# First-layer source-row loading: one tile in some groups moves from the Pool gathers to single-row loads on the SP queue, with the table stores rescheduled among them

A Trainium2 kernel in raw Bass, reviewed for correctness before it was run.

## The reference

~~~python
import numpy as np
import jax
import jax.numpy as jnp
def _softmax(x, axis=-1):
    return jax.nn.softmax(x, axis=axis)
def _gelu(x):
    return jax.nn.gelu(x, approximate=True)
def _silu(x):
    return jax.nn.silu(x)
def _sigmoid(x):
    return jax.nn.sigmoid(x)
def _layernorm(x, axis=-1, eps=1e-05):
    m = jnp.mean(x, axis=axis, keepdims=True)
    v = jnp.var(x, axis=axis, keepdims=True)
    return (x - m) / jnp.sqrt(v + eps)
def _scatter_add(tgt, idx, src, axis=0):
    return tgt.at[idx].add(src)
def _segment_sum(src, seg, n):
    return jax.ops.segment_sum(src, seg, n)
kernel_name = 'mk_gnn_resnorm_d2_gnn_r8_7e9587'
def setup_inputs(seed: int=0):
    np.random.seed(seed)
    _w = jnp.asarray
    def _rec_inputs():
        import jax
        import jax.numpy as jnp
        _gk = jax.random.key(seed)
        x = -0.0001006 + 1 * jax.random.normal(jax.random.fold_in(_gk, 1), (12500, 96), jnp.float32)
        _s = jax.random.randint(jax.random.fold_in(_gk, 2), (100000,), 0, 12500, jnp.int32)
        _d = jax.random.randint(jax.random.fold_in(_gk, 3), (100000,), 0, 12500, jnp.int32)
        _loop = jnp.arange(12500, dtype=jnp.int32)
        src = jnp.concatenate([_s, _d, _loop])
        dst = jnp.concatenate([_d, _s, _loop])
        _o = jnp.argsort(dst, stable=True)
        src = src[_o]
        dst = dst[_o]
        edge_attr_96 = 5.93493e-05 + 1.00006 * jax.random.normal(jax.random.fold_in(_gk, 12), (212500, 96), jnp.float32)
        return (x, src, dst, edge_attr_96)
    x, src, dst, edge_attr_96 = _rec_inputs()
    def _L0_gnn_setup():
        import jax, jax.numpy as jnp
        import numpy as np
        EPS = 1e-07
        BETA = 1.0
        key = jax.random.key(seed)
        k1, k2, k3, k4 = jax.random.split(key, 4)
        N, E, D_IN, D_OUT = (6250, 100000, 96, 96)
        feat = jax.random.normal(k1, (N, D_IN), dtype=jnp.float32)
        src = jax.random.randint(k2, (E,), 0, N, dtype=jnp.int32)
        dst = jax.random.randint(k3, (E,), 0, N, dtype=jnp.int32)
        W = jax.random.normal(k4, (D_IN, D_OUT), dtype=jnp.float32) / np.sqrt(D_IN)
        b = jnp.zeros((D_OUT,), dtype=jnp.float32)
        return {'feat': feat, 'src': src, 'dst': dst, 'W': W, 'b': b}
    _L0_gnn_all = _L0_gnn_setup()
    _L0_gnn_in = {k: v for k, v in _L0_gnn_all.items() if k in ('W', 'b')}
    del _L0_gnn_all
    def _L1_gnn_setup():
        import jax, jax.numpy as jnp
        import numpy as np
        N_NODES = 6250
        N_EDGES = 100000
        IN_DIM = 96
        NUM_HEADS = 8
        HEAD_DIM = IN_DIM // NUM_HEADS
        key = jax.random.key(seed)
        ks = jax.random.split(key, 11)
        s = 1.0 / np.sqrt(IN_DIM)
        return {'x': jax.random.normal(ks[0], (N_NODES, IN_DIM), dtype=jnp.float32), 'edge_index': jax.random.randint(ks[1], (2, N_EDGES), 0, N_NODES, dtype=jnp.int64), 'edge_attr': jax.random.normal(ks[2], (N_EDGES, IN_DIM), dtype=jnp.float32), 'Wq': jax.random.normal(ks[3], (IN_DIM, IN_DIM), dtype=jnp.float32) * s, 'bq': jax.random.normal(ks[4], (IN_DIM,), dtype=jnp.float32) * s, 'Wk': jax.random.normal(ks[5], (IN_DIM, IN_DIM), dtype=jnp.float32) * s, 'bk': jax.random.normal(ks[6], (IN_DIM,), dtype=jnp.float32) * s, 'We': jax.random.normal(ks[7], (IN_DIM, IN_DIM), dtype=jnp.float32) * s, 'be': jax.random.normal(ks[8], (IN_DIM,), dtype=jnp.float32) * s, 'Wv': jax.random.normal(ks[9], (IN_DIM, IN_DIM), dtype=jnp.float32) * s, 'bv': jax.random.normal(ks[10], (IN_DIM,), dtype=jnp.float32) * s}
    _L1_gnn_all = _L1_gnn_setup()
    _L1_gnn_in = {k: v for k, v in _L1_gnn_all.items() if k in ('Wq', 'bq', 'Wk', 'bk', 'We', 'be', 'Wv', 'bv')}
    del _L1_gnn_all
    return {'x': x, 'src': src, 'dst': dst, 'edge_attr_96': edge_attr_96, 'L0_gnn_W': _L0_gnn_in['W'], 'L0_gnn_b': _L0_gnn_in['b'], 'L1_gnn_Wq': _L1_gnn_in['Wq'], 'L1_gnn_bq': _L1_gnn_in['bq'], 'L1_gnn_Wk': _L1_gnn_in['Wk'], 'L1_gnn_bk': _L1_gnn_in['bk'], 'L1_gnn_We': _L1_gnn_in['We'], 'L1_gnn_be': _L1_gnn_in['be'], 'L1_gnn_Wv': _L1_gnn_in['Wv'], 'L1_gnn_bv': _L1_gnn_in['bv']}
def reference(x, src, dst, edge_attr_96, L0_gnn_W, L0_gnn_b, L1_gnn_Wq, L1_gnn_bq, L1_gnn_Wk, L1_gnn_bk, L1_gnn_We, L1_gnn_be, L1_gnn_Wv, L1_gnn_bv):
    import jax
    import jax.numpy as jnp
    def _L0_gnn_ref(feat, src, dst, W, b):
        import jax, jax.numpy as jnp
        import numpy as np
        EPS = 1e-07
        BETA = 1.0
        N = feat.shape[0]
        m = jax.nn.relu(feat[src]) + EPS
        logits = BETA * m
        seg_max = jax.ops.segment_max(logits, dst, num_segments=N)
        ex = jnp.exp(logits - seg_max[dst])
        denom = jax.ops.segment_sum(ex, dst, num_segments=N)
        a = ex / denom[dst]
        msg = jax.ops.segment_sum(a * m, dst, num_segments=N)
        feats = feat + msg
        return feats @ W + b
    def _L1_gnn_ref(x, edge_index, edge_attr, Wq, bq, Wk, bk, We, be, Wv, bv):
        import jax, jax.numpy as jnp
        import numpy as np
        N_NODES = 6250
        N_EDGES = 100000
        IN_DIM = 96
        NUM_HEADS = 8
        HEAD_DIM = IN_DIM // NUM_HEADS
        N = x.shape[0]
        H, D = (NUM_HEADS, HEAD_DIM)
        Q_h = (x @ Wq + bq).reshape(N, H, D)
        K_h = (x @ Wk + bk).reshape(N, H, D)
        V_h = (x @ Wv + bv).reshape(N, H, D)
        E = (edge_attr @ We + be).reshape(-1, H, D)
        src_idx = edge_index[0]
        dst_idx = edge_index[1]
        src = K_h[src_idx]
        dest = Q_h[dst_idx]
        score = src * dest / jnp.sqrt(jnp.asarray(D, x.dtype))
        score = score * E
        score = jnp.exp(jnp.clip(score.sum(-1, keepdims=True), -5.0, 5.0))
        msg = V_h[src_idx] * score
        wV = jax.ops.segment_sum(msg, dst_idx, num_segments=N)
        Z = jax.ops.segment_sum(score, dst_idx, num_segments=N)
        h_out = wV / (Z + 1e-06)
        return h_out.reshape(N, H * D)
    edge_index = jnp.stack([src, dst])
    x = _layernorm(x + _L0_gnn_ref(x, src, dst, L0_gnn_W, L0_gnn_b), axis=-1)
    x = _layernorm(x + _L1_gnn_ref(x, edge_index, edge_attr_96, L1_gnn_Wq, L1_gnn_bq, L1_gnn_Wk, L1_gnn_bk, L1_gnn_We, L1_gnn_be, L1_gnn_Wv, L1_gnn_bv), axis=-1)
    return x
_drawn_inputs = setup_inputs
def setup_inputs(seed=0):
    import zlib
    import numpy as np
    out = dict(_drawn_inputs(seed))
    spreads = {'L0_gnn_b': (0.0, 0.1)}
    factors = {}
    for name, (base, spread) in spreads.items():
        noise = np.random.default_rng([zlib.crc32(name.encode()), seed]).standard_normal(out[name].shape)
        drawn = base * np.exp(spread * noise) if base else spread * noise
        out[name] = jnp.asarray(drawn.astype(out[name].dtype))
    for name, factor in factors.items():
        out[name] = (out[name] * factor).astype(out[name].dtype)
    return out
~~~

## The kernel before

This version passed the check below.

Parts that the change does not touch are left out, as marked.

~~~python
from contextlib import ExitStack
import concourse.bass as bass
from concourse import mybir
from concourse.alu_op_type import AluOpType as ALU
FP32 = mybir.dt.float32
I32 = mybir.dt.int32
ACT = mybir.ActivationFunctionType
AX = mybir.AxisListType
DVE_ENGINE = mybir.EngineType.DVE
PE_ENGINE = mybir.EngineType.PE
POOL_ENGINE = mybir.EngineType.Pool
ACT_ENGINE = mybir.EngineType.Activation
SP_ENGINE = mybir.EngineType.SP
P = 128
NODES, EDGES, D, HEADS = 12500, 212500, 96, 8
HD = D // HEADS
NT = -(-NODES // P)
ET = -(-EDGES // P)
G = 4
NG = -(-ET // G)
TAIL_ROWS = -(-(EDGES - (ET - 1) * P) // 32) * 32
WIN = 64
CT = 4
CN = CT * P
NC = -(-NT // CT)
PER = -(-(CN * EDGES) // (NODES * G * P))
LAG = 4
RINGC = 4
RN = RINGC * CN
SW = RN + WIN
SLOTS = RINGC * CT
W0 = 2 * D
R0 = 8
R1 = 6
RO = 4
RE = 4
QA = 3
XP = 7
XN = NT // XP
W1 = D + HEADS
TINY = 1e-37
LIMIT = 64.0
EPS_MSG, EPS_LN, EPS_Z, CLIP = 1e-7, 1e-5, 1e-6, 5.0
def tiles_of_group(g):
    return min(G, ET - g * G)
def tiles_of_chunk(c):
    return min(CT, NT - c * CT)
def last_group(c):
    return min(PER * (c + 1) + LAG, NG - 1)
def build(nc, x, src_pt, dst_pt, first, ids, edge_t, w0, wqkv, we, out):
    ctx = ExitStack()
    with ctx:
        def sb(name, shape, dt=FP32):
            return ctx.enter_context(nc.sbuf_tensor(name, shape, dt))
        def ps(name, shape, dt=FP32):
            return ctx.enter_context(nc.psum_tensor(name, shape, dt))
        def sem(name):
            return ctx.enter_context(nc.semaphore(name))
        query = nc.dram_tensor("query", (NT * P + P, D), FP32, kind="Internal").ap()
        key_value = nc.dram_tensor("key_value", (NT * P, 2 * D), FP32, kind="Internal").ap()
        state0 = nc.dram_tensor("state0", (NT * P, 3 * D), FP32, kind="Internal").ap()
        state1 = nc.dram_tensor("state1", (NT * P, W1), FP32, kind="Internal").ap()
        projection = nc.dram_tensor("projection", (P, D), FP32, kind="Internal").ap()
        x1 = sb("x1", [P, NT, D])
        sums0 = sb("sums0", [P, SLOTS * W0])
        sums1 = sb("sums1", [W1, SW])
        rows = sb("rows", [P, R1, G, 2 * D])
        src_i = sb("src_i", [P, NG * G], I32)
        rel = sb("rel", [P, NG, G])
        lane = sb("lane", [P, NG, G])
        base = sb("base", [P, NG], I32)
        slot = sb("slot", [1, NG], I32)
        halves = sb("halves", [1, NG, 2], I32)
        done_to = sb("done_to", [P, (NG // PER + 2) * PER], I32)
        ahead = sb("ahead", [P, NG])
        ex = sb("ex", [P, 2, G, 2 * D])
        onehot = sb("onehot", [P, RO, G, P])
        onehot_t = sb("onehot_t", [P, 2, 2, P])
        ea = sb("ea", [D + 1, RE, G, P])
        qw = sb("qw", [P, RE, 2 * D])
        prod = sb("prod", [P, 2, G, D])
        score = sb("score", [P, 2, G, HEADS])
        vals = sb("vals", [P, 2, G, W1])
        merged = sb("merged", [P, CT, D])
        mt = sb("mt", [D + 1, CN])
        x1t = sb("x1t", [D + 1, CN])
        qkv = sb("qkv", [P, 2, CT, 3 * D])
        ys = sb("ys", [P, CT, D])
        outs = sb("outs", [P, 2, CT, D])
        bn = sb("bn", [P, CT, 6])
        mv = sb("mv", [P, CT, 2])
        inv = sb("inv", [P, CT])
        std = sb("std", [P, CT])
        zr = sb("zr", [P, CT, HEADS])
        iota_i = sb("iota_i", [P, P], I32)
        iota_w = sb("iota_w", [P, P])
        ident = sb("ident", [P, P])
# ... lines 98 to 106 left out
        gneg = sb("gneg", [P, 1])
        flag = sb("flag", [1, 1], I32)
        xr = rows[:, :, :, :].rearrange("p a b c -> p (a b c)")[:, 0:R0 * G * D].rearrange(
            "p (a b c) -> p a b c", b=G, c=D)
        dst_i = qkv[:, :, :, :].rearrange("p a b c -> p (a b c)")[:, 0:NG * G].bitcast(I32)
        line = qkv[0:1, :, :, :].rearrange("p a b c -> p (a b c)")
        e_ids = line[:, 0:2 * P].bitcast(I32)
        e_state, e_row, e_diff, e_query, e_proj, e_prod = (
            line[:, lo * D:hi * D] for lo, hi in ((3, 6), (6, 8), (8, 10), (10, 11), (11, 12), (12, 13)))
        onehot1 = onehot[:, :, :, :].rearrange("p a b c -> p (a b c)")[:, 0:RO * G * WIN].rearrange(
            "p (a b c) -> p a b c", b=G, c=WIN)
        banks = ps("banks", [P, 8, 512])
        ps_sum0 = [banks[:, b, 0:W0] for b in range(2)]
        ps_mt = banks[0:D, 2, :]
        ps_relu = [banks[:, 6 + b, 0:G * D].rearrange("p (a b) -> p a b", b=D) for b in range(2)]
        ps_y = banks[:, 2, 0:CT * D].rearrange("p (a b) -> p a b", b=D)
        ps_xt = banks[0:D, 3, :]
        ps_qkv = [banks[:, 4 + b, 0:3 * D] for b in range(2)]
        ps_misc = banks[:, 7, :]
        ps_e = [banks[:, b, 0:G * D] for b in range(2)]
        ps_q = [banks[:, 2 + b, 0:G * D] for b in range(2)]
        ps_t = banks[:, 4, 0:2 * P]
        ps_sum1 = [banks[0:W1, 5 + b, 0:WIN] for b in range(2)]
        ps_z = banks[:, 7, 0:CT * W1].rearrange("p (a b) -> p a b", b=W1)
        s_src = [sem(f"s_src{b}") for b in range(2)]
        s_dst = sem("s_dst")
        s_x = [sem(f"s_x{b}") for b in range(XP)]
        s_w = sem("s_w")
        s_const = sem("s_const")
        s_init = sem("s_init")
        s_dve = sem("s_dve")
        s_both = sem("s_both")
        s_flat = sem("s_flat")
        s_top = sem("s_top")
        s_spread = sem("s_spread")
        s_gneg = sem("s_gneg")
        s_flag = sem("s_flag")
        s_wi = sem("s_wi")
        s_row = [sem(f"s_row{r}") for r in range(R0)]
        s_relu = sem("s_relu")
        s_exp = sem("s_exp")
        s_p = sem("s_p")
        s_oh = sem("s_oh")
        s_sum = sem("s_sum")
        s_add = sem("s_add")
        s_zero = sem("s_zero")
        s_back0 = sem("s_back0")
        s_ma = sem("s_ma")
        s_msg = sem("s_msg")
        s_mtr = sem("s_mtr")
        s_mt = sem("s_mt")
        s_yx = sem("s_yx")
        s_y = sem("s_y")
        s_bn = sem("s_bn")
        s_ag = sem("s_ag")
        s_ve = sem("s_ve")
        s_var = sem("s_var")
        s_std = sem("s_std")
        s_norm = sem("s_norm")
        s_xtr = sem("s_xtr")
        s_x1t = sem("s_x1t")
        s_qkv = sem("s_qkv")
        s_ev = sem("s_ev")
        s_kvw = [sem(f"s_kvw{b}") for b in range(2)]
        s_pad = sem("s_pad")
        s_row1 = [sem(f"s_row1_{r}") for r in range(R1)]
        s_ea = [sem(f"s_ea{r}") for r in range(RE)]
        s_qw = [sem(f"s_qw{r}") for r in range(RE)]
# ... lines 175 to 219 left out
        s_pst = sem("s_pst")
        why = "first nodes of the groups are node numbers, and the ring's columns are below its length"
        def irregular(engine, kind):
            engine.wait_ge(s_flag, 1)
            return nc.values_load_multi_w_load_instructions(
                flag[0:1, 0:1], engines=[kind], min_val=0, max_val=1,
                skip_runtime_bounds_check_because="it is 0 or 1")[1][0]
        def group_values(kind, table, g, top):
            n = min(4, NG - g)
            return nc.values_load_multi_w_load_instructions(
                table[0:1, g:g + n], engines=[kind], min_val=0, max_val=top,
                skip_runtime_bounds_check_because=why)[1]
        def ring(c):
            return (c % RINGC) * CN
        def slots(c, n):
            lo = (c % RINGC) * CT * W0
            return sums0[:, lo:lo + n * W0].rearrange("p (k c) -> p k c", c=W0)
        block = ctx.enter_context(nc.Block())
        @block.sync
        def _(sp):
            def store_tables(c):
                b, n = c % 2, tiles_of_chunk(c)
                sp.wait_ge(s_ev, c * CT + n)
                lo, hi = c * CN, c * CN + n * P
                sp.dma_start(query[lo:hi, :].rearrange("(k p) c -> p k c", p=P),
                             qkv[:, b, 0:n, 0:D]).then_inc(s_kvw[b], 16)
                sp.dma_start(key_value[lo:hi, :].rearrange("(k p) c -> p k c", p=P),
                             qkv[:, b, 0:n, D:3 * D]).then_inc(s_kvw[b], 16)
            def store_out(c):
# ... lines 249 to 251 left out
            def tables_written():
                for b in range(2):
                    sp.wait_ge(s_kvw[b], 32 * ((NC + 1 - b) // 2))
            sp.dma_start(src_i[:, 0:R0 * G], src_pt[:, 0:R0 * G]).then_inc(s_src[0], 16)
            sp.dma_start(dst_i[:, :], dst_pt).then_inc(s_dst, 16)
            sp.dma_start(base[:, :], first.to_broadcast([P, NG])).then_inc(s_dst, 16)
            sp.dma_start(src_i[:, R0 * G:NG * G], src_pt[:, R0 * G:NG * G]).then_inc(s_src[1], 16)
            for b in range(XP):
                sp.dma_start(x1[:, b * XN:(b + 1) * XN, :], x[b * XN * P:(b + 1) * XN * P, :].rearrange(
# ... lines 261 to 264 left out
            sp.wait_ge(s_init, 1)
            sp.dma_start(query[NT * P:NT * P + P, :], zeros[:, 0:D]).then_inc(s_pad, 16)
            def edge_by_edge(gathers, s_edge, s_loaded, s_done, s_stored, state, new_state, before_tile=None):
                with sp.Fori(0, NG) as g:
                    for k in range(G):
                        t = g * G + k
                        sp.dma_start(e_ids, ids[bass.ds(t, 1), :]).then_inc(s_edge, 16)
                        sp.wait_ge(s_edge, g * (16 * G) + 16 * (k + 1))
                        sp.nop(nofuse=True)
                        if before_tile:
                            before_tile(g, k)
                        with sp.Fori(0, P) as u:
                            src, dst = (nc.values_load_multi_w_load_instructions(
                                e_ids[0:1, bass.ds(u + lo, 1)], engines=[SP_ENGINE], min_val=0, max_val=NT * P - 1,
                                skip_runtime_bounds_check_because="ids are node numbers")[1][0] for lo in (0, P))
                            rows_of = {"src": src, "dst": dst, "edge": u}
                            for to, table, which in gathers:
                                sp.dma_start(to, table[bass.ds(rows_of[which], 1), :]).then_inc(s_loaded, 16)
                            sp.wait_ge(s_done, g * (G * P) + u + (k * P + 1))
                            sp.nop(nofuse=True)
                            sp.dma_start(state[bass.ds(dst, 1), :], new_state).then_inc(s_stored, 16)
                            sp.wait_ge(s_stored, g * (16 * G * P) + u * 16 + (k * 16 * P + 16))
                            sp.nop(nofuse=True)
            with sp.If(1 - irregular(sp, SP_ENGINE)):
                def load_edges(g):
                    r, n = g % RE, tiles_of_group(g)
                    if g >= RE:
                        sp.wait_ge(s_ee, g - RE + 1)
                    sp.dma_start(ea[0:D, r, 0:n, :], edge_t[g].rearrange("c (k e) -> c k e", e=P)[:, 0:n, :]
                                 ).then_inc(s_ea[r], 16)
                def load_queries(g, node):
                    r = g % RE
                    if g >= RE:
                        sp.wait_ge(s_qe, g - RE + 1)
                    for half in range(2):
                        sp.dma_start(qw[half * WIN:(half + 1) * WIN, r, half * D:(half + 1) * D],
                                     query[bass.ds(node, WIN), :]).then_inc(s_qw[r], 16)
                for g in range(RE):
                    load_edges(g)
                for c in range(NC):
                    store_tables(c)
                sp.wait_ge(s_pad, 16)
                tables_written()
                for g in range(-QA, NG):
                    ahead_of = g + QA
                    if ahead_of < NG:
                        if ahead_of % 4 == 0:
                            nodes = group_values(SP_ENGINE, base, ahead_of, NT * P - 1)
                        load_queries(ahead_of, nodes[ahead_of % 4])
                    if g >= 0 and g + RE < NG:
                        load_edges(g + RE)
                    for c in range(NC):
                        if last_group(c) + 10 == g:
                            store_out(c)
                for c in range(NC):
                    if last_group(c) + 10 >= NG:
                        store_out(c)
                sp.nop(nofuse=True)
            with sp.If(irregular(sp, SP_ENGINE)):
                flat0 = state0.rearrange("(k p) c -> p k c", p=P)
                flat1 = state1.rearrange("(k p) c -> p k c", p=P)
                sp.dma_start(flat0, zeros[:, :].unsqueeze(1).to_broadcast([P, NT, 3 * D])).then_inc(s_prep, 16)
                sp.dma_start(flat1, zeros[:, 0:W1].unsqueeze(1).to_broadcast([P, NT, W1])).then_inc(s_prep, 16)
                sp.wait_ge(s_prep, 32)
                edge_by_edge([(e_row[:, 0:D], x, "src"), (e_state, state0, "dst")], s_eids, s_load, s_new,
                             s_store, state0, e_state)
                for c in range(NC):
                    lo, n = c * CN, tiles_of_chunk(c)
                    if c >= RINGC:
                        sp.wait_ge(s_zero, c - RINGC + 2)
                    sp.dma_start(slots(c, n), state0[lo:lo + n * P, D:3 * D].rearrange("(k p) c -> p k c", p=P)
                                 ).then_inc(s_back0, 16)
                    store_tables(c)
                tables_written()
                def project(g, k):
                    sp.dma_start(ea[0:D, 0, 0, :], edge_t[bass.ds(g, 1)].rearrange("a c n -> (a c) n")
                                 [:, k * P:(k + 1) * P]).then_inc(s_tin1, 16)
                    sp.wait_ge(s_pcp, g * G + (k + 1))
                    sp.nop(nofuse=True)
                    sp.dma_start(projection, prod[:, 0, 0, :]).then_inc(s_pst, 16)
                    sp.wait_ge(s_pst, g * (16 * G) + 16 * (k + 1))
                    sp.nop(nofuse=True)
                edge_by_edge([(e_row, key_value, "src"), (e_query, query, "dst"), (e_state[:, 0:W1], state1, "dst"),
                              (e_proj, projection, "edge")], s_eids1, s_load1, s_new1, s_store1, state1,
                             e_state[:, 0:W1], project)
                for c in range(NC):
                    lo, n = c * CN, tiles_of_chunk(c) * P
                    if c >= RINGC:
                        sp.wait_ge(s_zero1, c - RINGC + 2)
                    with nc.allow_non_contiguous_dma(reason="the ordered path turns its rows over"):
                        sp.dma_start(sums1[:, ring(c):ring(c) + n],
                                     state1[lo:lo + n, :].rearrange("n c -> c n")).then_inc(s_back1, 16)
                    store_out(c)
                sp.nop(nofuse=True)
            for b in range(2):
                sp.wait_ge(s_out[b], 16 * ((NC + 1 - b) // 2))
        @block.gpsimd
        def _(pool):
            pool.iota(iota_i[:, :], pattern=[[1, P]], base=0, channel_multiplier=0).then_inc(s_const, 1)
            pool.memset(ident[:, :], 1.0).then_inc(s_const, 1)
            pool.wait_ge(s_const, 2)
            pool.affine_select(out=ident[:, :], in_=ident[:, :], compare_op=ALU.is_equal, fill=0.0,
                               base=0, pattern=[[-1, P]], channel_multiplier=1).then_inc(s_const, 1)
            pool.iota(done_to[:, :], pattern=[[CN, NG // PER + 2], [0, PER]], base=-CN,
                      channel_multiplier=0).then_inc(s_const, 1)
            def gather(g, r, to, table, s):
                for u in range(tiles_of_group(g)):
                    n = TAIL_ROWS if g * G + u == ET - 1 else P
                    pool.indirect_dma_start(
                        out=to[0:n, r, u, :], out_offset=None, in_=table,
                        in_offset=bass.IndirectOffsetOnAxis(ap=src_i[0:n, g * G + u:g * G + u + 1], axis=0)
                    ).then_inc(s, 16)
            pool.wait_ge(s_src[0], 16)
            for g in range(R0):
                gather(g, g, xr, x, s_row[g])
            pool.wait_ge(s_src[1], 16)
            with pool.If(1 - irregular(pool, POOL_ENGINE)):
                for g in range(R0, NG):
                    pool.wait_ge(s_relu, g - R0 + 1)
                    gather(g, g % R0, xr, x, s_row[g % R0])
                for b in range(2):
                    pool.wait_ge(s_kvw[b], 32 * ((NC + 1 - b) // 2))
                for g in range(NG):
                    if g >= R1:
                        pool.wait_ge(s_vals, g - R1 + 1)
                    gather(g, g % R1, rows, key_value, s_row1[g % R1])
                pool.nop(nofuse=True)
        @block.tensor
        def _(pe):
            pe.wait_ge(s_const, 4)
            pe.wait_ge(s_both, 2)
            for j in range(2):
                last = nc.tensor.transpose(ps_misc[0:1, j * P:(j + 1) * P], both[:, j:j + 1], ident[:, :])
            last.then_inc(s_flat, 1)
            pe.wait_ge(s_top, 1)
            pe.wait_ge(s_init, 1)
            nc.tensor.matmul(ps_misc[:, 2 * P:2 * P + 1], ones[:, :], top1[:, 2:3], start=True,
                             stop=True).then_inc(s_spread, 1)
            pe.wait_ge(s_wi, 1)
            pe.wait_ge(s_w, 48)
            def turn_merged(c):
                pe.wait_ge(s_msg, c + 1)
                if c:
                    pe.wait_ge(s_yx, c)
                for u in range(tiles_of_chunk(c)):
                    last = nc.tensor.transpose(ps_mt[:, u * P:(u + 1) * P], merged[:, u, :], ident[:, :])
                last.then_inc(s_mtr, 1)
            def nodes_out(c):
                pe.wait_ge(s_mt, c + 1)
                for u in range(tiles_of_chunk(c)):
                    last = nc.tensor.matmul(ps_y[:, u, :], mt[:, u * P:(u + 1) * P], w0_sb[:, :], start=True, stop=True)
                last.then_inc(s_y, 1)
            def turn_nodes(c):
# ... lines 418 to 423 left out
            def project_nodes(c):
                pe.wait_ge(s_x1t, c + 1)
                for u in range(tiles_of_chunk(c)):
# ... lines 427 to 429 left out
                    nc.tensor.matmul(ps_qkv[k % 2], x1t[:, u * P:(u + 1) * P], wqkv_sb[:, :],
                                     start=True, stop=True).then_inc(s_qkv, 1)
            def turn_sums(c, n_added):
                pe.wait_ge(s_add1, n_added)
# ... lines 434 to 437 left out
                for u in range(tiles_of_chunk(c)):
                    lo = ring(c) + u * P
                    last = nc.tensor.transpose(ps_z[:, u, :], sums1[:, lo:lo + P], ident[0:W1, 0:W1])
                last.then_inc(s_z, 1)
            with pe.If(1 - irregular(pe, PE_ENGINE)):
                def sum_rows(g):
                    b, r, n = g % 2, g % RO, tiles_of_group(g)
                    pe.wait_ge(s_oh, g + 1)
                    pe.wait_ge(s_p, g + 1)
# ... lines 447 to 452 left out
                def node_stages(at):
                    for c in range(NC):
                        if last_group(c) + 1 == at:
                            turn_merged(c)
                        if last_group(c) + 3 == at:
                            nodes_out(c)
                        if last_group(c) + 7 == at:
                            turn_nodes(c)
                        if last_group(c) + 8 == at:
                            project_nodes(c)
                for g in range(NG):
# ... lines 464 to 467 left out
                pe.wait_ge(s_add, NG)
                pe.wait_ge(s_norm, NC)
                pe.wait_ge(s_x1t, NC)
                pe.wait_ge(s_ev, NT)
                def edge_products(g):
                    b, r = g % 2, g % RE
# ... lines 474 to 499 left out
                def sum_values(g):
                    b, n = g % 2, tiles_of_group(g)
                    pe.wait_ge(s_vals, g + 1)
                    if g >= 2:
# ... lines 504 to 512 left out
                for g in range(NG + 1):
# ... lines 514 to 518 left out
                    if g:
                        sum_values(g - 1)
                    for c in range(NC):
                        if last_group(c) + 3 == g:
                            turn_sums(c, last_group(c) + 1)
                for c in range(NC):
                    if last_group(c) + 3 > NG:
                        turn_sums(c, last_group(c) + 1)
                pe.nop(nofuse=True)
            with pe.If(irregular(pe, PE_ENGINE)):
                for c in range(NC):
                    turn_merged(c)
                    nodes_out(c)
                    turn_nodes(c)
                    project_nodes(c)
                with pe.Fori(0, NG * G) as t:
                    pe.wait_ge(s_tin1, t * 16 + 16)
                    nc.tensor.matmul(ps_e[0][:, 0:D], ea[:, 0, 0, :], we_sb[:, :], start=True,
                                     stop=True).then_inc(s_proj, 1)
                for c in range(NC):
                    pe.wait_ge(s_back1, 16 * (c + 1))
                    turn_sums(c, 0)
                pe.nop(nofuse=True)
        @block.scalar
        def _(act):
            def copy_merged(c):
                n = tiles_of_chunk(c) * P
                act.wait_ge(s_mtr, c + 1)
                if c:
                    act.wait_ge(s_y, c)
                nc.scalar.copy(mt[0:D, 0:n], ps_mt[:, 0:n]).then_inc(s_mt, 1)
            def root(c):
                n = tiles_of_chunk(c)
                act.wait_ge(s_var, c + 1)
                if c:
                    act.wait_ge(s_norm, c)
                nc.scalar.activation(std[:, 0:n], inv[:, 0:n], ACT.Sqrt).then_inc(s_std, 1)
            def copy_turned(c):
                n = tiles_of_chunk(c) * P
                act.wait_ge(s_xtr, c + 1)
                if c:
                    act.wait_ge(s_qkv, c * CT)
                nc.scalar.copy(x1t[0:D, 0:n], ps_xt[:, 0:n]).then_inc(s_x1t, 1)
            def copy_projected(c):
                if c >= 2:
                    act.wait_ge(s_kvw[c % 2], 32 * (c // 2))
                for u in range(tiles_of_chunk(c)):
                    k = c * CT + u
                    act.wait_ge(s_qkv, k + 1)
                    nc.scalar.copy(qkv[:, c % 2, u, :], ps_qkv[k % 2]).then_inc(s_ev, 1)
            def root1(c):
                n = tiles_of_chunk(c)
                act.wait_ge(s_var1, c + 1)
                nc.scalar.activation(std[:, 0:n], inv[:, 0:n], ACT.Sqrt).then_inc(s_std1, 1)
            with act.If(1 - irregular(act, ACT_ENGINE)):
                def relu_rows(g):
                    b, r, n = g % 2, g % R0, tiles_of_group(g)
                    act.wait_ge(s_row[r], 16 * G * (g // R0) + 16 * n)
                    if g >= 2:
                        act.wait_ge(s_p, g - 1)
                    nc.scalar.activation(ps_relu[b][:, 0:n, :], xr[:, r, 0:n, :], ACT.Relu).then_inc(s_relu, 1)
                def exp_rows(g):
                    b, n = g % 2, tiles_of_group(g)
                    act.wait_ge(s_relu, g + 1)
                    if g >= 2:
                        act.wait_ge(s_sum, g - 1)
                    nc.scalar.activation(ex[:, b, 0:n, 0:D], ps_relu[b][:, 0:n, :], ACT.Exp,
                                         bias=gneg[:, :]).then_inc(s_exp, 1)
                def node_stages(at):
                    for c in range(NC):
                        if last_group(c) + 2 == at:
                            copy_merged(c)
                        if last_group(c) + 4 == at:
                            root(c)
                        if last_group(c) + 7 == at:
                            copy_turned(c)
                        if last_group(c) + 8 == at:
                            copy_projected(c)
                act.wait_ge(s_gneg, 1)
                relu_rows(0)
                for g in range(NG):
                    if g + 1 < NG:
                        relu_rows(g + 1)
                    exp_rows(g)
                    node_stages(g - 2)
                for at in range(NG - 2, NG + 9):
                    node_stages(at)
                def copy_onehot(g):
                    act.wait_ge(s_tr1, g + 1)
                    if g >= 2:
                        act.wait_ge(s_qe, g - 1)
                    nc.scalar.copy(onehot_t[:, g % 2, :, :].rearrange("p a b -> p (a b)"), ps_t).then_inc(s_oht, 1)
                def exp_scores(g):
                    b, n = g % 2, tiles_of_group(g)
                    act.wait_ge(s_clip, g + 1)
                    if g >= 2:
                        act.wait_ge(s_sum1, g - 1)
                    nc.scalar.activation(vals[:, b, 0:n, D:W1], score[:, b, 0:n, :], ACT.Exp).then_inc(s_exp1, 1)
                copy_onehot(0)
                copy_onehot(1)
                for g in range(NG):
                    if g + 2 < NG:
                        copy_onehot(g + 2)
                    exp_scores(g)
                    for c in range(NC):
                        if last_group(c) + 6 == g:
                            root1(c)
                for c in range(NC):
                    if last_group(c) + 6 >= NG:
                        root1(c)
                act.nop(nofuse=True)
            with act.If(irregular(act, ACT_ENGINE)):
                with act.Fori(0, NG * G * P) as n:
                    act.wait_ge(s_diff, n + 1)
                    nc.scalar.activation(e_diff, e_diff, ACT.Exp).then_inc(s_eexp, 1)
                for c in range(NC):
                    copy_merged(c)
                    root(c)
                    copy_turned(c)
                    copy_projected(c)
                with act.Fori(0, NG * G) as t:
                    act.wait_ge(s_proj, t + 1)
                    nc.scalar.copy(prod[:, 0, 0, :], ps_e[0][:, 0:D]).then_inc(s_pcp, 1)
                    with act.Fori(0, P) as u:
                        act.wait_ge(s_clip1, t * P + u + 1)
                        nc.scalar.activation(e_prod[:, 0:HEADS], e_prod[:, 0:HEADS], ACT.Exp).then_inc(s_eexp1, 1)
                for c in range(NC):
                    root1(c)
                act.nop(nofuse=True)
        @block.vector
        def _(dve):
# ... lines 650 to 654 left out
            V = nc.vector
# ... lines 656 to 691 left out
            dve.wait_ge(s_init, 1)
            V.tensor_reduce(both[:, 1:2], lim[:, :], AX.X, ALU.max).then_inc(s_both, 1)
            def make_onehot0(g):
                n = tiles_of_group(g)
# ... lines 696 to 704 left out
            link(last)
            V.tensor_reduce(both[:, 0:1], xmax[:, :], AX.X, ALU.max).then_inc(s_both, 1)
            dve.wait_ge(s_w, 48)
            V.tensor_scalar(wqkv_sb[:, 0:D], wqkv_sb[:, 0:D], float(HD) ** -0.5, None, ALU.mult).then_inc(s_wi, 1)
            dve.wait_ge(s_flat, 1)
            link(V.tensor_reduce(top1[:, 0:2], ps_misc[0:1, 0:2 * P].rearrange("p (a b) -> p a b", b=P), AX.X, ALU.max))
            V.tensor_scalar(top1[:, 2:3], top1[:, 0:1], 0.0, -1.0, ALU.max, ALU.mult).then_inc(s_top, 1)
            link(V.tensor_scalar(top1[:, 3:4], top1[:, 0:1], LIMIT, None, ALU.is_gt))
            V.tensor_tensor(flag[:, :], top1[:, 3:4], top1[:, 1:2], ALU.max).then_inc(s_flag, 1)
            dve.wait_ge(s_spread, 1)
            V.tensor_copy(gneg[:, :], ps_misc[:, 2 * P:2 * P + 1]).then_inc(s_gneg, 1)
            def messages(c):
# ... lines 717 to 719 left out
                if c:
                    dve.wait_ge(s_mtr, c)
                V.tensor_scalar(to, total, TINY, None, ALU.max).then_inc(s_ma, 1)
                dve.wait_ge(s_ma, 3 * c + 1)
                V.reciprocal(to, to).then_inc(s_ma, 1)
                dve.wait_ge(s_ma, 3 * c + 2)
                V.tensor_tensor(to, to, weighted, ALU.mult).then_inc(s_ma, 1)
                dve.wait_ge(s_ma, 3 * c + 3)
                V.tensor_tensor(to, to, x1[:, c * CT:c * CT + n, :], ALU.add).then_inc(s_msg, 1)
                V.memset(slots(c, n), 0.0).then_inc(s_zero, 1)
            def node_stats(c):
# ... lines 731 to 743 left out
                dve.wait_ge(s_ag, c + 1)
                V.tensor_scalar(inv[:, 0:n], mv[:, 0:n, 1], EPS_LN, None, ALU.add).then_inc(s_ve, 1)
                dve.wait_ge(s_ve, c + 1)
                V.reciprocal(inv[:, 0:n], inv[:, 0:n]).then_inc(s_var, 1)
# ... lines 748 to 753 left out
            def quotients(c):
# ... lines 755 to 757 left out
                V.memset(sums1[:, o:o + n * P], 0.0).then_inc(s_zero1, 1)
                V.tensor_scalar(zr[:, 0:n, :], ps_z[:, 0:n, D:W1], EPS_Z, None, ALU.add).then_inc(s_zr, 1)
                dve.wait_ge(s_zr, 2 * c + 1)
                V.reciprocal(zr[:, 0:n, :], zr[:, 0:n, :]).then_inc(s_zr, 1)
# ... lines 762 to 767 left out
            def out_stats(c):
# ... lines 769 to 777 left out
                dve.wait_ge(s_ag1, c + 1)
                V.tensor_scalar(inv[:, 0:n], mv[:, 0:n, 1], EPS_LN, None, ALU.add).then_inc(s_ve1, 1)
                dve.wait_ge(s_ve1, c + 1)
                V.reciprocal(inv[:, 0:n], inv[:, 0:n]).then_inc(s_var1, 1)
# ... lines 782 to 789 left out
            with dve.If(1 - irregular(dve, DVE_ENGINE)):
# ... lines 791 to 835 left out
                def key_products(g):
                    b, r, n = g % 2, g % R1, tiles_of_group(g)
                    dve.wait_ge(s_row1[r], 16 * G * (g // R1) + 16 * n)
                    dve.wait_ge(s_qe, g + 1)
                    V.tensor_tensor(prod[:, b, 0:n, :], rows[:, r, 0:n, 0:D],
# ... lines 841 to 871 left out
                def fold_ring1(c):
                    dve.wait_ge(s_add1, last_group(c) + 1)
                    link(V.tensor_tensor(sums1[:, 0:WIN], sums1[:, 0:WIN], sums1[:, RN:SW], ALU.add))
                    V.memset(sums1[:, RN:SW], 0.0).then_inc(s_fold1, 1)
# ... lines 876 to 885 left out
                dve.wait_ge(s_sum, NG)
                dve.wait_ge(s_norm, NC)
                make_onehot1(0)
                make_onehot1(1)
# ... lines 890 to 911 left out
            with dve.If(irregular(dve, DVE_ENGINE)):
                top, weight, weighted = (e_state[:, k * D:(k + 1) * D] for k in range(3))
                m = e_row[:, 0:D]
                with dve.Fori(0, NG * G * P) as n:
                    dve.wait_ge(s_load, n * 32 + 32)
                    V.tensor_scalar(m, m, 0.0, EPS_MSG, ALU.max, ALU.add).then_inc(s_one, 1)
                    dve.wait_ge(s_one, n * 5 + 1)
                    V.tensor_tensor(e_prod, top, m, ALU.max).then_inc(s_one, 1)
                    dve.wait_ge(s_one, n * 5 + 2)
                    V.tensor_tensor(e_diff[:, 0:D], top, e_prod, ALU.subtract).then_inc(s_one, 1)
# ... lines 922 to 932 left out
                for c in range(NC):
# ... lines 934 to 936 left out
                    node_norm(c)
                dve.wait_ge(s_norm, NC)
                e_score = e_prod[:, 0:HEADS]
                total = e_state[:, D:W1]
                with dve.Fori(0, NG * G * P) as n:
# ... lines 942 to 947 left out
                    dve.wait_ge(s_one1, n * 5 + 3)
                    V.tensor_scalar(e_score, e_score, -CLIP, CLIP, ALU.max, ALU.min).then_inc(s_clip1, 1)
                    dve.wait_ge(s_eexp1, n + 1)
                    V.tensor_tensor(e_row[:, D:2 * D].rearrange("p (h d) -> p h d", d=HD),
# ... lines 952 to 963 left out
def kernel(x, src, dst, edge_attr_96, L0_gnn_W, L0_gnn_b, L1_gnn_Wq, L1_gnn_bq, L1_gnn_Wk, L1_gnn_bk,
# ... lines 965 to 989 left out
    aps = [nc.dram_tensor(k, v.shape, mybir.dt.from_np(v.dtype), kind="ExternalInput").ap()
           for k, v in arrays.items()]
    out = nc.dram_tensor("out", (P, NT, D), FP32, kind="ExternalOutput").ap()
# ... lines 993 to 996 left out
~~~

## The change

The first layer's gathers all go through the Pool queue. This version takes the fourth tile of every 22nd group, from group 25 on, off that queue. SP reads the tile's 128 source numbers into registers four at a time and loads each row of `x` into a two-slot buffer `single`; ScalarE then applies Relu to the three gathered tiles and the single-row tile separately. The stores of the query and key/value tables are interleaved with these loads at a lag of 30 groups, so that neither holds up the other.

~~~diff
--- before.py
+++ after.py
@@ -37,8 +37,11 @@
 QA = 3
 XP = 7
 XN = NT // XP
 W1 = D + HEADS
+ROW_FIRST, ROW_STEP = 25, 22
+ROW_TILES = max(0, (NG - 2 - ROW_FIRST) // ROW_STEP + 1)
+ROW_LOAD = 4
 TINY = 1e-37
 LIMIT = 64.0
 EPS_MSG, EPS_LN, EPS_Z, CLIP = 1e-7, 1e-5, 1e-6, 5.0
 def tiles_of_group(g):
@@ -46,8 +49,14 @@
 def tiles_of_chunk(c):
     return min(CT, NT - c * CT)
 def last_group(c):
     return min(PER * (c + 1) + LAG, NG - 1)
+def row_tile(g):
+    if g < ROW_FIRST or (g - ROW_FIRST) % ROW_STEP or (g - ROW_FIRST) // ROW_STEP >= ROW_TILES:
+        return None
+    return (g - ROW_FIRST) // ROW_STEP
+def gathered(g):
+    return G - 1 if row_tile(g) is not None else tiles_of_group(g)
 def build(nc, x, src_pt, dst_pt, first, ids, edge_t, w0, wqkv, we, out):
     ctx = ExitStack()
     with ctx:
         def sb(name, shape, dt=FP32):
@@ -65,8 +74,10 @@
         sums0 = sb("sums0", [P, SLOTS * W0])
         sums1 = sb("sums1", [W1, SW])
         rows = sb("rows", [P, R1, G, 2 * D])
         src_i = sb("src_i", [P, NG * G], I32)
+        single = sb("single", [P, 2, D])
+        single_i = sb("single_i", [1, ROW_TILES + 1, P], I32)
         rel = sb("rel", [P, NG, G])
         lane = sb("lane", [P, NG, G])
         base = sb("base", [P, NG], I32)
         slot = sb("slot", [1, NG], I32)
@@ -142,8 +153,10 @@
         s_gneg = sem("s_gneg")
         s_flag = sem("s_flag")
         s_wi = sem("s_wi")
         s_row = [sem(f"s_row{r}") for r in range(R0)]
+        s_single_i = sem("s_single_i")
+        s_single = [sem(f"s_single{b}") for b in range(2)]
         s_relu = sem("s_relu")
         s_exp = sem("s_exp")
         s_p = sem("s_p")
         s_oh = sem("s_oh")
@@ -298,12 +311,35 @@
                         sp.wait_ge(s_qe, g - RE + 1)
                     for half in range(2):
                         sp.dma_start(qw[half * WIN:(half + 1) * WIN, r, half * D:(half + 1) * D],
                                      query[bass.ds(node, WIN), :]).then_inc(s_qw[r], 16)
+                def load_single_rows(g):
+                    i = row_tile(g)
+                    if i >= 2:
+                        sp.wait_ge(s_relu, g - 2 * ROW_STEP + 1)
+                    for lo in range(0, P, ROW_LOAD):
+                        nodes = nc.values_load_multi_w_load_instructions(
+                            single_i[0:1, i, lo:lo + ROW_LOAD], engines=[SP_ENGINE], min_val=0, max_val=NT * P - 1,
+                            skip_runtime_bounds_check_because="ids are node numbers")[1]
+                        for k in range(ROW_LOAD):
+                            sp.dma_start(single[lo + k:lo + k + 1, i % 2, :], x[bass.ds(nodes[k], 1), :]
+                                         ).then_inc(s_single[i % 2], 16)
+                for i in range(ROW_TILES):
+                    t = (ROW_FIRST + i * ROW_STEP) * G + G - 1
+                    sp.dma_start(single_i[0:1, i, :], ids[t:t + 1, 0:P]).then_inc(s_single_i, 16)
                 for g in range(RE):
                     load_edges(g)
-                for c in range(NC):
-                    store_tables(c)
+                sp.wait_ge(s_single_i, 16 * ROW_TILES)
+                sp.nop(nofuse=True)
+                for g in range(NG):
+                    if row_tile(g) is not None:
+                        load_single_rows(g)
+                    for c in range(NC):
+                        if last_group(c) + 30 == g:
+                            store_tables(c)
+                for c in range(NC):
+                    if last_group(c) + 30 >= NG:
+                        store_tables(c)
                 sp.wait_ge(s_pad, 16)
                 tables_written()
                 for g in range(-QA, NG):
                     ahead_of = g + QA
@@ -366,29 +402,29 @@
             pool.affine_select(out=ident[:, :], in_=ident[:, :], compare_op=ALU.is_equal, fill=0.0,
                                base=0, pattern=[[-1, P]], channel_multiplier=1).then_inc(s_const, 1)
             pool.iota(done_to[:, :], pattern=[[CN, NG // PER + 2], [0, PER]], base=-CN,
                       channel_multiplier=0).then_inc(s_const, 1)
-            def gather(g, r, to, table, s):
-                for u in range(tiles_of_group(g)):
+            def gather(g, r, n_tiles, to, table, s):
+                for u in range(n_tiles):
                     n = TAIL_ROWS if g * G + u == ET - 1 else P
                     pool.indirect_dma_start(
                         out=to[0:n, r, u, :], out_offset=None, in_=table,
                         in_offset=bass.IndirectOffsetOnAxis(ap=src_i[0:n, g * G + u:g * G + u + 1], axis=0)
                     ).then_inc(s, 16)
             pool.wait_ge(s_src[0], 16)
             for g in range(R0):
-                gather(g, g, xr, x, s_row[g])
+                gather(g, g, gathered(g), xr, x, s_row[g])
             pool.wait_ge(s_src[1], 16)
             with pool.If(1 - irregular(pool, POOL_ENGINE)):
                 for g in range(R0, NG):
                     pool.wait_ge(s_relu, g - R0 + 1)
-                    gather(g, g % R0, xr, x, s_row[g % R0])
+                    gather(g, g % R0, gathered(g), xr, x, s_row[g % R0])
                 for b in range(2):
                     pool.wait_ge(s_kvw[b], 32 * ((NC + 1 - b) // 2))
                 for g in range(NG):
                     if g >= R1:
                         pool.wait_ge(s_vals, g - R1 + 1)
-                    gather(g, g % R1, rows, key_value, s_row1[g % R1])
+                    gather(g, g % R1, tiles_of_group(g), rows, key_value, s_row1[g % R1])
                 pool.nop(nofuse=True)
         @block.tensor
         def _(pe):
             pe.wait_ge(s_const, 4)
@@ -571,13 +607,17 @@
                 act.wait_ge(s_var1, c + 1)
                 nc.scalar.activation(std[:, 0:n], inv[:, 0:n], ACT.Sqrt).then_inc(s_std1, 1)
             with act.If(1 - irregular(act, ACT_ENGINE)):
                 def relu_rows(g):
-                    b, r, n = g % 2, g % R0, tiles_of_group(g)
-                    act.wait_ge(s_row[r], 16 * G * (g // R0) + 16 * n)
+                    b, r, n, i = g % 2, g % R0, gathered(g), row_tile(g)
+                    act.wait_ge(s_row[r], 16 * sum(gathered(k) for k in range(r, g + 1, R0)))
                     if g >= 2:
                         act.wait_ge(s_p, g - 1)
-                    nc.scalar.activation(ps_relu[b][:, 0:n, :], xr[:, r, 0:n, :], ACT.Relu).then_inc(s_relu, 1)
+                    last = nc.scalar.activation(ps_relu[b][:, 0:n, :], xr[:, r, 0:n, :], ACT.Relu)
+                    if i is not None:
+                        act.wait_ge(s_single[i % 2], 16 * P * (i // 2 + 1))
+                        last = nc.scalar.activation(ps_relu[b][:, n, :], single[:, i % 2, :], ACT.Relu)
+                    last.then_inc(s_relu, 1)
                 def exp_rows(g):
                     b, n = g % 2, tiles_of_group(g)
                     act.wait_ge(s_relu, g + 1)
                     if g >= 2:
~~~

## The check

The check is the build for the chip, then a run in the instruction-level simulator with its race detector on. The run must end, and the outputs must be finite and agree with the reference within bounds. The ways it can end:

A. it passes
B. a data race: two accesses to the same memory (SBUF, PSUM or DRAM) that nothing orders, a PSUM bank conflict among them
C. a semaphore race: a wait that different increments can meet, or an increment or clear that is not ordered with a wait and can change what the wait sees
D. deadlock or hang: instructions wait on each other for ever, whether the build finds the cycle, the simulator stops, or the run times out
E. NaN or inf turns up in an output or on the way
F. wrong values: finite, but they differ from the reference by more than the check allows
G. a read of memory that was never written or still holds another tile's data, or an access out of bounds
H. the build refuses the kernel: no space, an operand or instruction that the hardware rules do not allow, or a check of the builder such as low-precision accumulation
I. the chip stops the program with an error

## The review, before the run

Sizes used below: ET = 1661, NG = 416, NC = 25, PER = 17. `ROW_TILES` = (414 − 25)//22 + 1 = 18, so the row groups are 25, 47, …, 399. None is below R0 = 8 and none is the short last group, so `gathered(g)` = 3 always leaves exactly one tile to load.

**Deadlock between SP and ScalarE (most at risk).** SP now mixes waits on `s_ev` and `s_relu` with loads that ScalarE needs.
- `store_tables(c)` runs at SP step last_group(c)+30. `copy_projected(c)` runs in ScalarE trip last_group(c)+10, after `relu_rows(last_group(c)+11)`. By then SP has issued every row tile up to last_group(c)+30, so the `s_ev` wait never needs an unissued row.
- `copy_projected(c)` waits for the stores of chunk c−2. For ordinary chunks these stand at SP step last_group(c)−4. Loads before that step need at most Relu of group last_group(c)−48, long finished.
- At the end, chunks 22, 23 and 24 (last groups 395, 412, 415) fall in the tail loop, after row group 399 has been issued. `copy_projected(24)` needs store 22, which needs only ScalarE trip 405. No cycle.
- A row group g stands behind stores that need ScalarE trip g−21 or earlier.

**`single` reuse.** DMA writes it and ScalarE reads it. Tile i ≥ 2 waits `s_relu, g - 2 * ROW_STEP + 1`. For i = 2, g = 69, the value is 26, which `relu_rows(25)` supplies on its second activation, the one that reads `single`. Safe.

**`s_single` counts.** There are 128 DMAs of 16 per tile. The wait is `16 * P * (i // 2 + 1)`, the full total for that parity, 18432 at most. The next tile of that parity is issued only after this one's Relu, so no later increment can fill the count. The Trainium skill's DMA: Bandwidth & Descriptors page warns about exactly that case; it is closed here.

**`s_row` counts.** The new wait sums `gathered(k)` over k = r, r+8, …, g, matching Pool's loop when a group issues three gathers instead of four. The gather for g+8 still waits for `s_relu` ≥ g+1. The second layer passes `tiles_of_group(g)` and keeps its old formula.

**`s_relu`.** It gets one increment per group, on `last`. In row groups the first activation carries none, but ScalarE is strict FIFO, so the second's completion covers it. The kernel already relies on this form on PE (`last.then_inc(s_mtr, 1)`). `exp_rows` and Pool therefore see the whole group.

**PSUM.** Both activations write bank 6+b, after `s_p` ≥ g−1. Index n = 3 is the fourth D-wide slice of 4·96 columns, inside the bank. Consumers of the complete group follow the last increment, so the bank × quadrant rule of the skill's PSUM page holds as before.

**Indices.** `ids[t, 0:P]` holds sources, as `for lo in (0, P)` in the ordered path shows. t = g·4+3 ≤ 1599, a full real tile. `x` has NT·P = 12544 rows. All 128 partitions of `single` are written (32 × 4). The stale fourth tile of the `xr` slot is not read.

**`single_i`.** The 18 DMAs are awaited by `16 * ROW_TILES` before the first register load. It is a separate buffer, not part of the `qkv` alias.

**Build.** The new buffers take 768 + 9728 bytes per partition. The visible tensors add to about 162 KB, and the omitted ones look like a few KB, so it fits the roughly 208 KiB in the skill's SBUF page. Three semaphores are added. Four-value loads already occur in `group_values`, and the dynamic row DMA matches `query[bass.ds(node, WIN), :]`.

**Numerics.** The same rows, the same Relu and the same order of sums.

Least trust: the interleaved SP loop, since a large enough slip in the 30-group lag would stop the run; the numbers leave margin at both ends.

Chances: A 0.87, B 0.03, C 0.02, D 0.03, E 0.005, F 0.015, G 0.01, H 0.015, I 0.005.
Forecast: A

## The result

The version passed the check. It also gave the right result on a Trainium2 chip.

## An earlier try

An earlier version of this change deadlocked:

~~~text
DeadlockException: Deadlock detected!
simulate(): machine quiescent with 8 timeline(s) still parked — deadlock:
  core 0 I-103: parked on SemWait { wait: SyncWait { sync_type: semaphore, id: 155, ant_name: Some("s_ev"), wait_mode: sem_ge_imm, wait_value: Some(4), wait_reg: None }, receive_overhead_ns: 0 }
  core 0 I-22897: parked on SemWait { wait: SyncWait { sync_type: semaphore, id: 132, ant_name: Some("s_relu"), wait_mode: sem_ge_imm, wait_value: Some(26), wait_reg: None }, receive_overhead_ns: 8 }
  core 0 I-33405: parked on SemWait { wait: SyncWait { sync_type: semaphore, id: 134, ant_name: Some("s_p"), wait_mode: sem_ge_imm, wait_value: Some(25), wait_reg: None }, receive_overhead_ns: 12 }
  core 0 I-46653: parked on SemWait { wait: SyncWait { sync_type: semaphore, id: 130, ant_name: Some("s_single0"), wait_mode: sem_ge_imm, wait_value: Some(2048), wait_reg: None }, receive_overhead_ns: 8 }
  core 0 I-46655: parked on DeviceAcquire { device: Engine { engine: Activation, component: WAIT_STAGE }, role: OTHER, parts: DeviceParts { mask: 65535, mode: 0 } }
[cut]
~~~

From that version to this one:

~~~diff
--- before.py
+++ after.py
@@ -328,22 +328,22 @@
                     sp.dma_start(single_i[0:1, i, :], ids[t:t + 1, 0:P]).then_inc(s_single_i, 16)
                 for g in range(RE):
                     load_edges(g)
                 sp.wait_ge(s_single_i, 16 * ROW_TILES)
                 sp.nop(nofuse=True)
                 for g in range(NG):
                     if row_tile(g) is not None:
                         load_single_rows(g)
                     for c in range(NC):
-                        if last_group(c) + 8 == g + ROW_STEP:
+                        if last_group(c) + 30 == g:
                             store_tables(c)
                 for c in range(NC):
-                    if last_group(c) + 8 - ROW_STEP >= NG:
+                    if last_group(c) + 30 >= NG:
                         store_tables(c)
                 sp.wait_ge(s_pad, 16)
                 tables_written()
                 for g in range(-QA, NG):
                     ahead_of = g + QA
                     if ahead_of < NG:
                         if ahead_of % 4 == 0:
                             nodes = group_values(SP_ENGINE, base, ahead_of, NT * P - 1)
                         load_queries(ahead_of, nodes[ahead_of % 4])
~~~

## Why

The first suspicion for this change is a cycle between SP and ScalarE. SP's loop now holds both `load_single_rows(g)`, which ScalarE's Relu needs, and `store_tables(c)`, which waits for ScalarE's `copy_projected(c)`.

The earlier try shows that cycle closed. There the store of chunk c stood at the step with `last_group(c) + 8 == g + ROW_STEP`. `last_group(0)` is 17 + 4 = 21, so the store of chunk 0 stood at SP step 7, ahead of the load for group 25.
- SP's wait there is `sp.wait_ge(s_ev, c * CT + n)`, value 4. The tool prints a parked wait on `s_ev` for 4.
- ScalarE calls `relu_rows(25)` in trip 24, where it waits for 16 · 128 = 2048 on `s_single[0]`. The tool prints that too.
- `copy_projected(0)`, which raises `s_ev`, runs at stage 29, in trip 31, after that wait.

SP therefore stood before the loads that ScalarE needed, and ScalarE seven trips before the copies that SP needed. The other printed semaphore waits fit as consequences. The 26 on `s_relu` is Pool's wait before gathering group 33 (33 − 8 + 1). SP's own wait at group 69 has the same value, but SP had not got that far. The 25 on `s_p` fits `sum_rows(24)`; the lines that raise `s_p` are left out.

The shown step to the passing version changes only the store's place, to `last_group(c) + 30 == g`. Now, when SP issues row group g, the stores ahead of it have `last_group(c)` at most g − 31. They need ScalarE trip g − 21 or earlier, while `relu_rows(g)` runs in trip g − 1.

The opposite direction also holds. `copy_projected(c)` waits for the stores of chunk c − 2, at SP step `last_group(c)` − 4 for ordinary chunks. The loads ahead of that step need at most the Relu of group `last_group(c)` − 48. Chunks 22, 23 and 24 fall into the tail, after row group 399.

On the printed lines, the same arithmetic puts the smallest lag safe for any row spacing at 11 and, for the spacing of 22 used here, the largest near 89. Only −14 and +30 were run.

The other risky places:
- **Reuse of `single`.** `sp.wait_ge(s_relu, g - 2 * ROW_STEP + 1)` waits for the Relu of the previous tile in the slot. With one less in the value, this wait by itself would not cover that Relu (not run).
- **`last.then_inc(s_relu, 1)`.** The increment sits on the second activation. On the first, this reuse wait by itself would no longer cover the second activation's read, and the wait in `exp_rows` would no longer cover the second activation's write (not run).
- **`s_row`.** The wait sums `gathered(k)` over the slot's earlier groups. The old formula counts four gathers for every earlier group of the slot, so after a row group it would ask for 16 more than Pool supplies, and ScalarE would stop (not run).
- **`s_single`.** The wait takes the slot's whole total, and the next tile of that slot is issued only after this Relu, so no later increment can meet it.

The evidence does not show whether the irregular path ran, or whether the change saves time.

## On a chip

The version also gave the right result on a Trainium2 chip, which does not show what other completion timings or other inputs would give. The Trainium skill's page DMA: Bandwidth & Descriptors says that DMAs from one issuing engine need not complete in order; by the code, each wait on `s_single` takes the full total of its slot, so it does not depend on that order.

## The review in hindsight

The forecast was right. The step that decided it was the SP and ScalarE comparison in both directions: "By then SP has issued every row tile up to last_group(c)+30" for the wait on `s_ev`, and the margin of g − 21 for the stores that stand before a row group, and "Loads before that step need at most Relu of group last_group(c)−48" for ScalarE's wait on `s_kvw`. The review also named the interleaved SP loop as the place of least trust, since a large enough slip in the lag would stop the run; the earlier try failed there, with the store of chunk 0 at SP step 7 and the loads for group 25 behind it.

One small flaw lies in the space count. The sentence about 162 KB follows the new buffers without saying whether they are included. The printed tensors come to about 162 KB without them and about 173 KB with them. Either fits the usable space, so the conclusion stands.

## What to carry to other kernels

When one queue holds both loads that another engine needs and stores that wait on that engine, write each side's position as a trip number. Check both directions: what the stores ahead of a load wait for, and what the loads ahead of a store wait for when the engine waits on that store. Count the first and last chunks by hand; in the earlier try, chunk 0's store at step 7 stood ahead of the load for group 25 and stopped the run. When some trips of a loop issue fewer DMAs, recompute every wait on that semaphore as a sum over the trips.
